# A change to a kernel

A Trainium2 kernel in raw Bass. Each change is traced through the code before it is run; then its result is given, and at the end why.

## The inputs

From the reference program:

~~~python
kernel_name = 'mk_gnn_resnorm_d2_gnn_r32_d3fb3a'
~~~

The reference program's inputs, by name, type and shape:

~~~text
x: float32 [3125, 128]
src: int32 [103125]
dst: int32 [103125]
edge_attr_64: float32 [103125, 64]
edge_weight: float32 [103125]
L1_gnn_W_node: float32 [128, 128]
L1_gnn_W_edge: float32 [128, 64]
L1_gnn_a: float32 [4, 96]
~~~

## The kernel

This version passes the check below. Parts that the changes do not touch are left out, as marked.

~~~python
from contextlib import ExitStack
import numpy as np
import concourse.bass as bass
from concourse import mybir
F32, BF16, F16, I32, I16 = (mybir.dt.float32, mybir.dt.bfloat16, mybir.dt.float16, mybir.dt.int32, mybir.dt.int16)
ALU, ACT = mybir.AluOpType, mybir.ActivationFunctionType
AX = mybir.AxisListType
P = 128
N, D, E, DE = 3125, 128, 103125, 64
H, HD = 4, 32
NB = -(-N // P)
NL = N - (NB - 1) * P
NP = NB * P
RS = 112
SH = 31
HE = SH * P
NH = -(-E // HE)
NG = NH // 2
SG = 2 * SH
NT = NH * SH
LP, LU = divmod(E - (NH - 1) * HE, SH)
RW = -(-E // P)
RF, RL = divmod(E, RW)
LAYERS = 3
GW = D + 2 * H
MW = D + H + 1
TBL = NP + 2 * P
EPS = 1e-5
BANK = 512
BPB = BANK // P
U = 64
HP = U // 2
W1, WR = 375, 275
assert W1 * WR == E and RF == P - 1 and RL >= U
HIP = NB + 1
REC = 6
NCH = -(-NB // 4)
PC = 5
NPC = NB // PC
RING = 6
UNITS = [(k, u, min(2, SH - u)) for k in range(2) for u in range(0, SH, 2)]
CHUNKS = [UNITS[i:i + BPB] for i in range(0, len(UNITS), BPB)]
NC = len(CHUNKS)
NE = NG * NC
EPRE = 3 * NC
EPB = 4
ER = 4
DR = 5
RR = 3
LB = 4
SETS = U // 4
UP = float(2 ** 14)
FAR = -float(2 ** 127)
GONE = 3.0e38
TPG = 5
SPH = -(-SH // TPG)
CUT = (0, 12, 24, 25)
assert NE - EPRE == EPB * 20 and NPC * PC == NB
def build(nc, x, src, dst, edge_attr, edge_weight, w_node, w_edge, att, out):
    ctx = ExitStack()
    def dram(name, shape, dt):
        return nc.dram_tensor(name, shape, dt, kind="Internal").ap()
    rec_d = dram("rec_d", (P * RW + U, REC), BF16)
    adj = dram("adj", (NB, P, HIP * P), F32)
    lh_d = dram("lh_d", (NB, P, 2 * U * 2), BF16)
    slp = dram("slp", (2, NT, P), BF16)
    z_d = dram("z_d", (E + U, H), F32)
    g_x = [dram(f"g_x{l}", (TBL, D), F32) for l in range(LAYERS + 1)]
    g_h, g_max, g_sum = dram("g_h", (TBL, GW), F32), dram("g_max", (TBL, H), F32), dram("g_sum", (TBL, MW), F32)
    with ctx:
        def sb(name, shape, dt, c=ctx):
            return c.enter_context(nc.sbuf_tensor(name, shape, dt))
        ident, ones = sb("ident", [P, P], F32), sb("ones", [P, P], F32)
        iota_lo, iota_hi = sb("iota_lo", [P, P], BF16), sb("iota_hi", [P, HIP], BF16)
        Jb, J16 = sb("Jb", [P, U], BF16), sb("J16", [P, U], F16)
        lane, dnode = sb("lane", [P, 1], F32), sb("dnode", [P, NB], F32)
        far = sb("far", [P, H, NB], BF16)
        acat, wn, we2 = sb("acat", [P, 3, H], F32), sb("wn", [P, D], F32), sb("we2", [P, 2, DE], F32)
        wext, wedge = sb("wext", [P, GW], F32), sb("wedge", [P, 2 * H], F32)
        st = sb("st", [P, 4, NB], F32)
        junk = sb("junk", [P, D], F32)
        bad, flag = sb("bad", [P, 3], F32), sb("flag", [P, 1], I32)
        off = sb("off", [P, NB], I32)
        negb = sb("negb", [P, NB, U], BF16)
        sdst = sb("sdst", [P, NB, H], F32)
        Tp, tps = sb("Tp", [P, 3, H, NB], BF16), sb("tps", [P, 2, BPB, H], F32)
# ... lines 87 to 90 left out
        with ExitStack() as early:
# ... lines 92 to 108 left out
            with ExitStack() as c:
                L = [sb(f"L{i}", [P, HP, P], BF16, c) for i in range(LB)]
# ... lines 111 to 113 left out
                Z = sb("Z", [P, 2, 5, P], BF16, c)
                dup = sb("dup", [P, 3, 5, U, 2], BF16, c)
                rows = [sb(f"rows{i}", [P, 8, BPB, P], F32, c) for i in range(2)]
        with ExitStack() as c:
            pieces = sb("pieces", [P, RING, PC, BANK], F32, c)
            yT, x1T = sb("yT", [P, 2, BANK], F32, c), sb("x1T", [P, 2, BANK], F32, c)
            xb = sb("xb", [P, NB, D], F32, c)
            src_t = sb("src_t", [P, NT], I32, c)
            lohi_i, lohi_f = sb("lohi_i", [P, 2, NT], I32, c), sb("lohi_f", [P, 2, NT], F32, c)
            slt = sb("slt", [P, 2, 7, P], BF16, c)
            lob, hib = sb("lob", [P, 4, HE], BF16, c), sb("hib", [P, 3, HE], BF16, c)
            sel = sb("sel", [P, 2, SH, H], F32, c)
        with ExitStack() as c:
            g_w = sb("g_w", [P, NT], F32, c)
            g_back = sb("g_back", [P, LAYERS, NB, D], F32, c)
            g_x1T = sb("g_x1T", [P, P], F32, c)
            hx = sb("hx", [P, NB, GW], F32, c)
            g_src, g_dst = sb("g_src", [P, NT], I32, c), sb("g_dst", [P, NT], I32, c)
            g_ki, g_so = sb("g_ki", [P, 2], I32, c), sb("g_so", [P, 1], I32, c)
            g_key = sb("g_key", [P, 4], F32, c)
# ... lines 134 to 150 left out
            am2, ex = sb("am2", [P, 2, H, U], F32, c), sb("ex", [P, 2, H, U], F32, c)
            Z16 = sb("Z16", [P, 2, 2, H, P], F16, c)
            wdup = sb("wdup", [P, 2, 2 * H, U, 2], F16, c)
            mx, sm = sb("mx", [P, 2, H], F32, c), sb("sm", [P, 3, H], F32, c)
            fm, fe = sb("fm", [P, 2, 2, H], F32, c), sb("fe", [P, 2, 2, H], F32, c)
            miss = sb("miss", [P, NB], F32, c)
            scale = sb("scale", [P, NB, H], F32, c)
            oT, on = sb("oT", [P, P], F32, c), sb("on", [P, D], F32, c)
        bank = [ctx.enter_context(nc.psum_tensor(f"bank{i}", [P, BANK], F32)) for i in range(8)]
        names = """consts clears ld_f ld_d ld_s ld_w ld_wt ld_x ea0 ea1 diag_ready fb_ps fb_sb bad_sb bad_ps flag_ready
            wp1 wp2 wp3 wr1 wr2 ints rec_out rowi_ready dr0 dr1 dr2 dr3 dr4 dr_used off_ready wt_ps wt_sb
            eaT_ps eaT_sb eaT_used elog_sb
            recs0 recs1 recs2 z_dve z_act clean j_ps dup_sb dup0 dup1 dup2 lh_ready oct_ps oct_sb adj0 adj1
            ld_st ld_sc lohi_sb lohi_ps slt_sb slp_out pc0 pc1 pc2 pc3 pc4 pc5 pc_used yT_sb yt_ps xb_sb y3_sb less_ready squares
            var_ready std_ready x1_ready x1T_ps x1T_sb h_ps h_sb part_ready
            bc0 bc1 bc2 bc3 bh0 bh1 bh2 lt_ready p4_ps p4_sb  z_ready z_out z_pad pad_out
            zr0 zr1 zr2 lhd0 lhd1 lhd2 s1_sb e_sb zhi_sb zlo_sb q_ps wdup_sb hx_ready set_ps set_sb pr_ps oT_sb t_ps fin_sb y_sb outs scale_sb
            g_init g_ld g_zeroed g_x0 g_keys g_bc g_in0 g_in1 g_in2 g_in3 g_in4 g_armed g_msgs g_arg g_ex g_tot g_news g_out
            g_done g_back g_hr g_fin g_emn g_x1 g_T g_Ts g_h g_hs""".split()
        s = {n: ctx.enter_context(nc.semaphore(n)) for n in names}
        e_rows = lambda t: t[0:RF * RW].rearrange("(r w) -> r w", w=RW)
        e_rest = lambda t: t[RF * RW:E].rearrange("(r w) -> r w", r=1)
        i16 = lambda a: a.bitcast(I16).rearrange("p (n k) -> p n k", k=2)[:, :, 0]
        ANY_LAYERS = [("spmm", g_x[l], g_x[l + 1], 2) for l in range(LAYERS)]
        ANY_ATT = [("max", g_h, g_max, 3), ("sum", g_h, g_sum, 3)]
        passes = ANY_LAYERS + ANY_ATT
        def edge_tiles(eng, tiles, edges, signal):
            full = NH - 1
            split = lambda a: a.rearrange("p (h u) -> p h u", u=SH)
            eng.dma_start(split(tiles)[:, 0:full, :],
                          edges[0:full * HE].rearrange("(h p u) -> p h u", p=P, u=SH)).then_inc(signal, 16)
            last = edges[full * HE:E]
            eng.dma_start(tiles[0:LP, full * SH:NT], last[0:LP * SH].rearrange("(p u) -> p u", u=SH)).then_inc(signal, 16)
            eng.dma_start(tiles[LP:LP + 1, full * SH:full * SH + LU],
                          last[LP * SH:LP * SH + LU].rearrange("(o u) -> o u", o=1)).then_inc(signal, 16)
        def blocks_of(c):
            return range(4 * c, min(NB, 4 * c + 4))
        block = ctx.enter_context(nc.Block())
        @block.sync
        def _(sp):
            sp.wait_ge(s["clears"], 4)
            firsts = dst[0:E].rearrange("(r w) -> r w", w=W1)[:, 0:1]
            for k in range(3):
                r0, r1 = k * P, min(WR, (k + 1) * P)
                sp.dma_start(fcol[0:r1 - r0, k:k + 1], firsts[r0:r1, :], allow_slow_non_contiguous=True).then_inc(s["ld_f"], 16)
            def load_rows(a, t, n):
                sp.dma_start(a[0:RS, 0:RW], e_rows(t)[0:RS, :]).then_inc(s[n], 16)
                sp.dma_start(a[RS:RF, 0:RW], e_rows(t)[RS:RF, :]).then_inc(s[n], 16)
                sp.dma_start(a[RF:RF + 1, 0:RL], e_rest(t)).then_inc(s[n], 16)
            load_rows(dst_h, dst, "ld_d")
            sp.dma_start(dst_h[0:RS, RW:RW + U], e_rows(dst)[1:RS + 1, 0:U]).then_inc(s["ld_d"], 16)
            sp.dma_start(dst_h[RS:RF - 1, RW:RW + U], e_rows(dst)[RS + 1:RF, 0:U]).then_inc(s["ld_d"], 16)
            sp.dma_start(dst_h[RF - 1:RF, RW:RW + U], e_rest(dst)[:, 0:U]).then_inc(s["ld_d"], 16)
            load_rows(w_r, edge_weight, "ld_w")
            load_rows(src_r, src, "ld_s")
            for h in range(H):
                sp.dma_start(acat[h * HD:(h + 1) * HD, :, h], att[h, :].rearrange("(k d) -> d k", k=3),
                             allow_slow_non_contiguous=True).then_inc(s["ld_wt"], 16)
            sp.dma_start(wn[:, :], w_node).then_inc(s["ld_wt"], 16)
            for k in range(2):
                sp.dma_start(we2[:, k, :], w_edge).then_inc(s["ld_wt"], 16)
            def load_attr(g):
                buf, last = g % 2, g == NG - 1
                view = edge_attr[g * (SG * P):g * (SG * P) + (HE if last else SG * P), :]\
                    .rearrange("(k p u) d -> k p (u d)", p=P, u=SH)
                for k in range(1 if last else 2):
                    sp.dma_start(ea[:, buf, k, :, :].rearrange("p u d -> p (u d)"), view[k]).then_inc(s[f"ea{buf}"], 16)
                if last:
                    rest = edge_attr[(NH - 1) * HE:E, :]
                    sp.dma_start(ea[0:LP, buf, 1, :, :].rearrange("p u d -> p (u d)"),
                                 rest[0:LP * SH, :].rearrange("(p u) d -> p (u d)", u=SH)).then_inc(s[f"ea{buf}"], 16)
                    sp.dma_start(ea[LP:LP + 1, buf, 1, 0:LU, :].rearrange("p u d -> p (u d)"),
                                 rest[LP * SH:LP * SH + LU, :].rearrange("(o u) d -> o (u d)", o=1)).then_inc(s[f"ea{buf}"], 16)
            load_attr(0)
            load_attr(1)
            sp.wait_ge(s["consts"], 4)
            sp.dma_start(xs[:, 0:NB - 1, :], x[0:(NB - 1) * P, :].rearrange("(b p) d -> p b d", p=P)).then_inc(s["ld_x"], 16)
            for r0, r1 in ((0, 48), (48, NL)):
                sp.dma_start(xs[r0:r1, NB - 1, :], x[(NB - 1) * P + r0:(NB - 1) * P + r1, :]).then_inc(s["ld_x"], 16)
            sp.dma_start(rec_d[P * RW:P * RW + U, :].rearrange("(o u) f -> o (u f)", o=1), zrec[0:1, :]).then_inc(s["rec_out"], 16)
            sp.wait_ge(s["wp3"], 1)
# ... lines 232 to 237 left out
            def store_dup(j):
                sp.wait_ge(s["dup_sb"], j + 1)
                sp.dma_start(lh_d[j, :, :], dup[:, j % 3, 0:2, :, :].rearrange("p q u k -> p (q u k)")).then_inc(s[f"dup{j % 3}"], 16)
# ... lines 241 to 256 left out
                                         rows[j % 2][r0:r0 + HIP, :, :, :].rearrange("i o v n -> i (o v) n")).then_inc(s[f"adj{j % 2}"], 16)
            def load_piece(n):
                c, q = n // NPC % NCH, n % NPC
                if n >= RING:
                    sp.wait_ge(s["pc_used"], n - RING + 1)
                w = len(blocks_of(c)) * P
                sp.dma_start(pieces[:, n % RING, :, 0:w], adj[q * PC:(q + 1) * PC, :, c * BANK:c * BANK + w].rearrange("j p n -> p j n"))\
                    .then_inc(s[f"pc{n % RING}"], 16)
            def load_half(h):
                b, d = h % 4, h % 3
                if h >= 4:
                    sp.wait_ge(s["p4_ps"], (h - 3) * SPH)
                sp.dma_start(lob[:, b, :], slp[0, h * SH:(h + 1) * SH, :].rearrange("(o t) e -> o (t e)", o=1)
                             .broadcast_to([P, HE])).then_inc(s[f"bc{b}"], 16)
                if h >= 3:
                    sp.wait_ge(s["p4_ps"], (h - 2) * SPH)
                sp.dma_start(hib[:, d, :], slp[1, h * SH:(h + 1) * SH, :].rearrange("(o t) e -> o (t e)", o=1)
                             .broadcast_to([P, HE])).then_inc(s[f"bh{d}"], 16)
            def layers():
                sp.wait_ge(s["elog_sb"], NG)
                sp.wait_ge(s["adj0"], 64 * (NB - NB // 2))
                sp.wait_ge(s["adj1"], 64 * (NB // 2))
                for k in range(3):
                    sp.wait_ge(s[f"dup{k}"], 16 * len(range(k, NB, 3)))
                for n in range(RING):
                    load_piece(n)
                sp.wait_ge(s["ld_sc"], 1)
                edge_tiles(sp, src_t[:, :], src, s["ld_st"])
                for n in range(RING, RING + 5):
                    load_piece(n)
                sp.wait_ge(s["slt_sb"], 14)
                for k in range(2):
                    for q in range(7):
                        r = min(P, NT - q * P)
                        sp.dma_start(slp[k, q * P:q * P + r, :], slt[0:r, k, q, :]).then_inc(s["slp_out"], 16)
                for n in range(RING + 5, LAYERS * NCH * NPC - 12):
                    load_piece(n)
                sp.wait_ge(s["slp_out"], 16 * 14)
                for h in range(3):
                    load_half(h)
                for n in range(LAYERS * NCH * NPC - 12, LAYERS * NCH * NPC):
                    load_piece(n)
            def store_half(h):
                sp.wait_ge(s["z_ready"], h + 1)
                a = elog[:, h * SH:(h + 1) * SH, :]
                n = P if h < NH - 1 else LP
                sp.dma_start(z_d[h * HE:h * HE + n * SH, :].rearrange("(p u) f -> p (u f)", u=SH),
                             a[0:n, :, :].rearrange("p u f -> p (u f)")).then_inc(s["z_out"], 16)
                if h == NH - 1:
                    sp.dma_start(z_d[E - LU:E, :].rearrange("(o u) f -> o (u f)", o=1),
                                 a[LP:LP + 1, 0:LU, :].rearrange("p u f -> p (u f)")).then_inc(s["z_out"], 16)
            def scores():
                sp.wait_ge(s["z_pad"], 1)
                sp.dma_start(z_d[E:E + U, :].rearrange("(o u) f -> o (u f)", o=1),
                             sel[0:1, 0:2, :, :].rearrange("p k u h -> p (k u h)")[:, 0:U * 2].rearrange("p (o n) -> p o n", o=1)
                             .broadcast_to([1, 2, U * 2])).then_inc(s["pad_out"], 16)
                for h in range(NH):
                    if h + 3 < NH:
                        load_half(h + 3)
                    store_half(h)
            def attention():
                for j in range(NB):
                    if j >= 3:
                        sp.wait_ge(s["hx_ready"], 2 * (j - 2))
                    else:
                        sp.wait_ge(s["z_out"], 16 * (NH + 1))
                    sp.dma_start(lhd[:, j % 3, :, :, :].rearrange("p q u k -> p (q u k)"), lh_d[j, :, :]).then_inc(s[f"lhd{j % 3}"], 16)
                for k in range(3):
# ... lines 325 to 331 left out
            def any_path():
# ... lines 333 to 341 left out
                for t in g_x + [g_h, g_max, g_sum]:
                    w = t.shape[1]
                    sp.dma_start(t.rearrange("(p r) w -> p r w", p=P), g_zero[:, 0:w].rearrange("p (o w) -> p o w", o=1)
                                 .broadcast_to([P, TBL // P, w])).then_inc(s["g_zeroed"], 16)
                sp.wait_ge(s["g_zeroed"], 16 * (LAYERS + 4))
                sp.wait_ge(s["ld_x"], 48)
                sp.dma_start(g_x[0][0:NP, :].rearrange("(b p) d -> p b d", p=P), xs[:, :, :]).then_inc(s["g_x0"], 16)
                sp.wait_ge(s["g_done"], LAYERS * NT + 1)
                for l in range(LAYERS):
                    sp.dma_start(g_back[:, l, :, :], g_x[l + 1][0:NP, :].rearrange("(b p) d -> p b d", p=P)).then_inc(s["g_back"], 16)
                sp.wait_ge(s["g_hs"], NB)
                sp.dma_start(g_h[0:NP, :].rearrange("(b p) d -> p b d", p=P), hx[:, :, :]).then_inc(s["g_hr"], 16)
                sp.wait_ge(s["g_done"], len(passes) * NT + 1)
                sp.wait_ge(s["g_hr"], 16)
                sp.dma_start(g_num[:, :, :], g_sum[0:NP, :].rearrange("(b p) d -> p b d", p=P)).then_inc(s["g_fin"], 16)
# ... lines 357 to 360 left out
                sp.wait_ge(s["outs"], 32)
            sp.wait_ge(s["flag_ready"], 1)
            plain = sp.value_load(flag[0:1, 0:1], min_val=0, max_val=1)
            with sp.If(plain):
# ... lines 365 to 371 left out
        def _(pool):
            pool.iota(dst_h[:, :], pattern=[[1, RW + U]], base=4000, channel_multiplier=0).then_inc(s["clears"], 1)
            pool.memset(fcol[:, :], 5000).then_inc(s["clears"], 1)
            pool.memset(acat[:, :, :], 0.0).then_inc(s["clears"], 1)
            pool.memset(w_r[:, :], 0.0)
            pool.memset(src_r[:, :], 0).then_inc(s["clears"], 1)
            c = s["consts"]
            pool.memset(ident[:, :], 0.0).then_inc(c, 1)
            pool.memset(ones[:, :], 1.0).then_inc(c, 1)
            pool.memset(xs[:, NB - 1, :], 0.0).then_inc(c, 1)
            pool.memset(zrec[:, :], 0.0).then_inc(c, 1)
            pool.memset(Jb[:, :], 0.0).then_inc(c, 1)
            pool.memset(far[:, :, :], FAR).then_inc(c, 1)
            pool.wait_ge(c, 6)
            pool.affine_select(out=ident[:, :], in_=ident[:, :], compare_op=ALU.not_equal, fill=1.0, base=0,
                               pattern=[[-1, P]], channel_multiplier=1).then_inc(c, 1)
            pool.iota(dnode[:, :], pattern=[[P, NB]], base=0, channel_multiplier=1,
                      allow_small_or_imprecise_dtypes=True).then_inc(c, 1)
            pool.iota(lane[:, :], pattern=[[0, 1]], base=0, channel_multiplier=1,
                      allow_small_or_imprecise_dtypes=True).then_inc(c, 1)
            pool.iota(iota_lo[:, :], pattern=[[1, P]], base=0, channel_multiplier=0,
                      allow_small_or_imprecise_dtypes=True).then_inc(c, 1)
            pool.iota(iota_hi[:, :], pattern=[[1, HIP]], base=0, channel_multiplier=0,
                      allow_small_or_imprecise_dtypes=True).then_inc(c, 1)
            turned = Jb[:, :].rearrange("p (o c v) -> p o c v", c=2, v=BPB)
            steps = [[-BPB, 8], [-HP, 2], [-1, BPB]]
            pool.affine_select(out=turned, in_=turned, compare_op=ALU.not_equal, fill=1.0, base=0,
                               pattern=steps, channel_multiplier=1).then_inc(c, 1)
            pool.affine_select(out=far[:, :, :], in_=far[:, :, :], compare_op=ALU.not_equal, fill=0.0, base=0,
                               pattern=[[0, H], [-1, NB]], channel_multiplier=1).then_inc(c, 1)
            pool.wait_ge(c, 13)
            pool.affine_select(out=turned, in_=turned, compare_op=ALU.not_equal, fill=1.0, base=-U,
                               pattern=steps, channel_multiplier=1).then_inc(c, 1)
            pool.wait_ge(c, 14)
            pool.tensor_copy(J16[:, :], Jb[:, :]).then_inc(c, 1)
            pool.wait_ge(s["rowi_ready"], 1)
            rows = dst.rearrange("(r w) -> r w", w=W1)
            for j in range(NB):
                if j >= DR:
                    pool.wait_ge(s["dr_used"], j - DR + 1)
                pool.indirect_dma_start(out=drow[:, j % DR, :], out_offset=None, in_=rows,
                                        in_offset=bass.IndirectOffsetOnAxis(ap=rowi[:, j:j + 1], axis=0)).then_inc(s[f"dr{j % DR}"], 16)
            def adjacency():
                pool.wait_ge(s["off_ready"], 1)
                pool.wait_ge(s["rec_out"], 32)
                for j in range(NB):
                    if j >= RR:
                        pool.wait_ge(s["z_dve"], j - RR + 1)
                        pool.wait_ge(s["z_act"], j - RR + 1)
                    pool.indirect_dma_start(out=recs[:, j % RR, :, :].rearrange("p u f -> p (u f)"), out_offset=None, in_=rec_d,
                                            in_offset=bass.IndirectOffsetOnAxis(ap=off[:, j:j + 1], axis=0))\
                        .then_inc(s[f"recs{j % RR}"], 16)
            def attention():
                pool.wait_ge(s["z_out"], 16 * (NH + 1))
                for j in range(NB):
                    if j >= 3:
                        pool.wait_ge(s["s1_sb"], j - 2)
                    pool.indirect_dma_start(out=zr[:, j % 3, :, :].rearrange("p u f -> p (u f)"), out_offset=None, in_=z_d,
                                            in_offset=bass.IndirectOffsetOnAxis(ap=off[:, j:j + 1], axis=0))\
                        .then_inc(s[f"zr{j % 3}"], 16)
            def any_tiles(k):
                kind, table, result, gathers = passes[k]
                n0 = k * NT
                with pool.Fori(0, NT) as t:
                    pool.wait_ge(s["g_keys"], t + (n0 + 1))
                    pool.sem_inc(s["g_armed"], 1)
                    def gather(rows, t_, col, w):
                        pool.indirect_dma_start(out=rows[:, 0:w], out_offset=None, in_=t_,
                                                in_offset=bass.IndirectOffsetOnAxis(ap=g_ki[:, col:col + 1], axis=0))\
                            .then_inc(s[f"g_in{k}"], 16)
# ... lines 442 to 449 left out
                    pool.indirect_dma_start(out=result, out_offset=bass.IndirectOffsetOnAxis(ap=g_so[:, 0:1], axis=0),
                                            in_=g_new[:, 0:result.shape[1]], in_offset=None).then_inc(s["g_out"], 16)
                    pool.wait_ge(s["g_out"], t * 16 + (n0 + 1) * 16)
                    pool.sem_inc(s["g_done"], 1)
            def any_path():
# ... lines 455 to 466 left out
                pool.affine_select(out=g_low[:, :], in_=g_low[:, :], compare_op=ALU.is_ge, fill=0.0, base=-1,
                                   pattern=[[-1, P]], channel_multiplier=1).then_inc(g, 1)
                pool.sem_inc(s["g_done"], 1)
                pool.wait_ge(s["g_x0"], 16)
# ... lines 471 to 473 left out
                for k in range(LAYERS, len(passes)):
                    any_tiles(k)
            pool.wait_ge(s["flag_ready"], 1)
            plain = pool.value_load(flag[0:1, 0:1], min_val=0, max_val=1)
            with pool.If(plain):
# ... lines 479 to 483 left out
        def _(pe):
            pe.wait_ge(s["consts"], 15)
            pe.wait_ge(s["ld_wt"], 16 * (H + 3))
            pe.transpose(bank[0][:, 0:D], wn[:, :], ident[:, :])
            pe.matmul(bank[1][:, 0:2 * H], wn[:, :], acat[:, 0:2, :].rearrange("p k h -> p (k h)"), start=True, stop=True)
# ... lines 489 to 519 left out
            def turn_records(j):
                pe.wait_ge(s["z_dve"], j + 1)
                pe.wait_ge(s["z_act"], j + 1)
                if j >= 1:
                    pe.wait_ge(s["dup_sb"], j)
                else:
                    pe.wait_ge(s["wt_sb"], 1)
                for q in range(5):
                    m = pe.matmul(bank[2][:, q * U:(q + 1) * U], Z[:, j % 2, q, :], Jb[:, :], start=True, stop=True)
                m.then_inc(s["j_ps"], 1)
# ... lines 530 to 562 left out
            def chunk_turned(l, c):
                n = l * NCH + c
                pe.wait_ge(s["yT_sb"], n + 1)
                if 2 <= n < 2 * NCH + 2:
                    pe.wait_ge(s["xb_sb"], n - 1)
                elif n >= 2:
                    pe.wait_ge(s["y3_sb"], n - 2 * NCH - 1)
                for k, b in enumerate(blocks_of(c)):
                    m = pe.transpose(bank[2 + n % 2][:, k * P:(k + 1) * P], yT[:, n % 2, k * P:(k + 1) * P], ident[:, :])
                m.then_inc(s["yt_ps"], 1)
            def x1_turned(c):
                pe.wait_ge(s["x1_ready"], c + 1)
                if c >= 1:
                    pe.wait_ge(s["x1T_sb"], c)
                for k, b in enumerate(blocks_of(c)):
                    m = pe.transpose(bank[4][:, k * P:(k + 1) * P], xs[:, b, :], ident[:, :])
                m.then_inc(s["x1T_ps"], 1)
            def node_products(c):
                pe.wait_ge(s["x1T_sb"], c + 1)
                if c >= 1:
                    pe.wait_ge(s["h_sb"], c)
                for k, b in enumerate(blocks_of(c)):
                    m = pe.matmul(bank[5 + k // 2][:, k % 2 * GW:(k % 2 + 1) * GW], x1T[:, c % 2, k * P:(k + 1) * P], wext[:, :],
                                  start=True, stop=True)
                m.then_inc(s["h_ps"], 1)
            def layers():
                for l in range(LAYERS):
                    cur = (xs, xa, xb)[l]
                    for c in range(NCH):
                        n = l * NCH + c
                        w = len(blocks_of(c)) * P
                        if n >= 2:
                            pe.wait_ge(s["yT_sb"], n - 1)
                        for q in range(NPC):
                            i = n * NPC + q
                            if n == 0 and q == 0:
                                pe.wait_ge(s["ld_x"], 48)
                                pe.wait_ge(s["oct_sb"], 8 * NB)
                            if l and c == 0 and q == 0:
                                chunk_turned(l - 1, NCH - 1)
                                pe.wait_ge(s["xb_sb"], l * NCH)
                            pe.wait_ge(s[f"pc{i % RING}"], 16 * (i // RING + 1))
                            for k in range(PC):
                                b = q * PC + k
                                rhs = pieces[:, i % RING, k, 0:w]
                                m = pe.matmul(bank[n % 2][:, 0:w], cur[:, b, :], rhs, start=(b == 0), stop=(b == NB - 1))
                            m.then_inc(s["pc_used"], 1)
                            if q == 0 and c >= 1:
                                chunk_turned(l, c - 1)
                            if q == 1 and l == 2 and c >= 2:
                                node_products(c - 2)
                            if q == 3 and l == 2 and c >= 1:
                                x1_turned(c - 1)
                            if q == 2 and l == 0 and c == 1:
                                turn_sources()
                chunk_turned(2, NCH - 1)
                node_products(NCH - 2)
                x1_turned(NCH - 1)
                node_products(NCH - 1)
            def turn_sources():
                pe.wait_ge(s["lohi_sb"], 1)
                for k in range(2):
                    for q in range(7):
                        n = k * 7 + q
                        r = min(P, NT - q * P)
                        if n >= 4:
                            pe.wait_ge(s["slt_sb"], n - 3)
                        pe.transpose(bank[4 + n % 4][0:r, 0:P], lohi_f[:, k, q * P:q * P + r], ident[:, :]).then_inc(s["lohi_ps"], 1)
            def scores():
# ... lines 632 to 634 left out
                for h in range(NH):
                    pe.wait_ge(s["lt_ready"], h + 1)
                    for t0 in range(0, SH, TPG):
                        if i >= 6:
                            pe.wait_ge(s["p4_sb"], i - 5)
                        for t in range(t0, min(SH, t0 + TPG)):
                            o = bank[i % 6][:, (t - t0) * H * NB:(t - t0 + 1) * H * NB]
                            for k in range(3):
                                pe.matmul(o, lob[:, h % 4, t * P:(t + 1) * P], Tp[:, k, :, :].rearrange("p h i -> p (h i)"),
                                          start=(k == 0), stop=False)
                            m = pe.matmul(o, hib[:, h % 3, t * P:(t + 1) * P], far[:, :, :].rearrange("p h i -> p (h i)"),
                                          start=False, stop=True)
                        m.then_inc(s["p4_ps"], 1)
                        i += 1
            def turn_weights(j):
                pe.wait_ge(s["zhi_sb"], j + 1)
                pe.wait_ge(s["zlo_sb"], j + 1)
                if j >= 1:
                    pe.wait_ge(s["wdup_sb"], j)
                if j >= 3:
                    pe.wait_ge(s["fin_sb"], j - 2)
                for q in range(2 * H):
                    m = pe.matmul(bank[6][:, q * U:(q + 1) * U], Z16[:, j % 2, q // H, q % H, :], J16[:, :], start=True, stop=True)
                m.then_inc(s["q_ps"], 1)
# ... lines 659 to 672 left out
            def product(j, lo, hi):
                if lo == 0:
                    pe.wait_ge(s["set_sb"], 16 * (j + 1))
                    if j >= 1:
                        pe.wait_ge(s["oT_sb"], j)
                for i in range(lo, hi):
                    for h in range(H):
                        m = pe.matmul(bank[7][h * HD:(h + 1) * HD, 0:P], xa[:, i, h * HD:(h + 1) * HD], Att[j % 2][:, h * NB + i, :],
                                      start=(i == 0), stop=(i == NB - 1), tile_position=(0, h * HD))
                if hi == NB:
                    m.then_inc(s["pr_ps"], 1)
            def turn_result(j):
                pe.wait_ge(s["oT_sb"], j + 1)
                pe.wait_ge(s["wdup_sb"], min(NB, j + 3))
                if j >= 1:
                    pe.wait_ge(s["fin_sb"], j)
                pe.transpose(bank[6][:, 0:P], oT[:, :], ident[:, :]).then_inc(s["t_ps"], 1)
            def attention():
                pe.wait_ge(s["p4_sb"], NH * SPH)
                turn_weights(0)
                for j in range(NB + 2):
# ... lines 694 to 777 left out
            def split_records(j):
                act.wait_ge(s[f"recs{j % RR}"], 16 * (j // RR + 1))
                act.wait_ge(s["clean"], 1)
                if j >= 2:
                    act.wait_ge(s["j_ps"], j - 1)
                for d in range(2):
                    rows = slice(d * U, (d + 1) * U)
                    m = act.copy(Z[rows, j % 2, 0:2, d * U:(d + 1) * U], recs[rows, j % RR, :, 0:2].rearrange("p u f -> p f u"))
                m.then_inc(s["z_act"], 1)
            def duplicate(j):
                act.wait_ge(s["j_ps"], j + 1)
                if j >= 3:
                    act.wait_ge(s["lh_ready"], 2 * (j - 2))
                    act.wait_ge(s[f"dup{j % 3}"], 16 * (j // 3))
                act.copy(dup[:, j % 3, :, :, :].rearrange("p q u k -> p (q u) k"),
                         bank[2][:, 0:5 * U].rearrange("p (n o) -> p n o", o=1).broadcast_to([P, 5 * U, 2])).then_inc(s["dup_sb"], 1)
            def octet(n, o):
                j, hf = divmod(n, 2)
                m = 4 * n + o
                if hf == 0 and o == 0 and j >= 2:
                    act.wait_ge(s[f"adj{j % 2}"], 64 * (j // 2))
                act.wait_ge(s["oct_ps"], m + 1)
                act.copy(rows[j % 2][0:U + 2 * HIP, hf * 4 + o, :, :].rearrange("p v n -> p (v n)"), bank[m % 2][0:U + 2 * HIP, :])\
                    .then_inc(s["oct_sb"], 1)
# ... lines 802 to 824 left out
            def chunk_evacuated(n):
                w = len(blocks_of(n % NCH)) * P
                act.wait_ge(s["pc_used"], (n + 1) * NPC)
                if n == 0:
                    act.wait_ge(s["adj0"], 64 * (NB - NB // 2))
                    act.wait_ge(s["adj1"], 64 * (NB // 2))
                if n >= 2:
                    act.wait_ge(s["yt_ps"], n - 1)
                act.copy(yT[:, n % 2, 0:w], bank[n % 2][:, 0:w]).then_inc(s["yT_sb"], 1)
            def sources_turned():
                for n in range(14):
                    k, q = divmod(n, 7)
                    r = min(P, NT - q * P)
                    act.wait_ge(s["lohi_ps"], n + 1)
                    act.copy(slt[0:r, k, q, :], bank[4 + n % 4][0:r, 0:P]).then_inc(s["slt_sb"], 1)
            def squares_of(c):
                act.wait_ge(s["less_ready"], c + 1)
                for b in blocks_of(c):
                    m = act.activation(junk[:, :], xs[:, b, :], ACT.Square, bias=st[:, 0, b:b + 1], accum_out=st[:, 1, b:b + 1])
                    act.drain()
                act.sem_inc(s["squares"], 1)
                bs = blocks_of(c)
                act.wait_ge(s["var_ready"], c + 1)
                act.activation(st[:, 2, bs[0]:bs[-1] + 1], st[:, 1, bs[0]:bs[-1] + 1], ACT.Sqrt).then_inc(s["std_ready"], 1)
            def x1_turned(c):
                w = len(blocks_of(c)) * P
                act.wait_ge(s["x1T_ps"], c + 1)
                if c >= 2:
                    act.wait_ge(s["h_ps"], c - 1)
                act.copy(x1T[:, c % 2, 0:w], bank[4][:, 0:w]).then_inc(s["x1T_sb"], 1)
            def nodes_out(c):
                act.wait_ge(s["h_ps"], c + 1)
                if c >= 2:
                    act.wait_ge(s["part_ready"], c - 1)
                bs = blocks_of(c)
                for k in range(0, len(bs), 2):
                    n = min(2, len(bs) - k)
                    hp = bank[5 + k // 2][:, 0:n * GW].rearrange("p (b n) -> p b n", b=n)
                    act.copy(xa[:, bs[k]:bs[k] + n, :], hp[:, :, 0:D])
                    m = act.copy(sc8[:, c % 2, k:k + n, :], hp[:, :, D:GW])
                m.then_inc(s["h_sb"], 1)
            def layers():
                for n in range(2 * NCH):
                    if n == 1:
                        sources_turned()
                    chunk_evacuated(n)
                    act.wait_ge(s["yt_ps"], n + 1)
                    bs = blocks_of(n % NCH)
                    act.copy((xa, xb)[n // NCH][:, bs[0]:bs[-1] + 1, :].rearrange("p b d -> p (b d)"),
                             bank[2 + n % 2][:, 0:len(bs) * P]).then_inc(s["xb_sb"], 1)
                for c in range(NCH):
                    chunk_evacuated(2 * NCH + c)
                    if c >= 2:
                        nodes_out(c - 2)
                    squares_of(c)
                    x1_turned(c)
                nodes_out(NCH - 2)
                nodes_out(NCH - 1)
# ... lines 883 to 895 left out
            def duplicate_weights(j):
                act.wait_ge(s["q_ps"], j + 1)
                if j >= 2:
                    act.wait_ge(s["hx_ready"], 2 * (j - 1))
                act.copy(wdup[:, j % 2, :, :, :].rearrange("p q u k -> p (q u) k"),
                         bank[6][:, :].rearrange("p (n o) -> p n o", o=1).broadcast_to([P, BANK, 2])).then_inc(s["wdup_sb"], 1)
            def weights_set(j, q):
                i = 16 * j + q
                if q == 0 and j >= 2:
                    act.wait_ge(s["pr_ps"], j - 1)
                act.wait_ge(s["set_ps"], i + 1)
                p0 = q % 2 * HP + q // 2 * BPB
                o = Att[j % 2][:, :, :].rearrange("p i (d q) -> p d i q", d=2)[:, :, :, p0:p0 + BPB]
                for d in range(2):
                    m = act.copy(o[:, d, :, :], bank[i % 3 * 2 + d][:, 0:4 * H * NB].rearrange("p (q i) -> p i q", q=4))
                m.then_inc(s["set_sb"], 1)
            def result_evacuated(j):
                act.wait_ge(s["pr_ps"], j + 1)
                if j >= 1:
                    act.wait_ge(s["t_ps"], j)
                act.copy(oT[:, :], bank[7][:, 0:P]).then_inc(s["oT_sb"], 1)
            def last_norm(k):
                act.wait_ge(s["less_ready"], NCH + k + 1)
                for b in range(CUT[k], CUT[k + 1]):
                    act.activation(junk[:, :], xs[:, b, :], ACT.Square, bias=st[:, 0, b:b + 1], accum_out=st[:, 1, b:b + 1])
                    act.drain()
                act.sem_inc(s["squares"], 1)
                act.wait_ge(s["var_ready"], NCH + k + 1)
                act.activation(st[:, 2, CUT[k]:CUT[k + 1]], st[:, 1, CUT[k]:CUT[k + 1]], ACT.Sqrt).then_inc(s["std_ready"], 1)
# ... lines 925 to 971 left out
        def _(dve):
# ... lines 973 to 987 left out
            dve.tensor_tensor(bad[:, 2:3], bad[:, 0:1], bad[:, 1:2], ALU.add).then_inc(s["bad_sb"], 1)
# ... lines 989 to 997 left out
            dve.tensor_tensor(wt[:, 1, :], wt[:, 0, :], rec[:, :, 3], ALU.subtract).then_inc(s["wr2"], 1)
            dve.wait_ge(s["fb_sb"], 1)
            for j in range(NB):
                dve.tensor_scalar(pj[:, j % 2, 0:WR], fbs[:, :], dnode[:, j:j + 1], 0.0, ALU.is_lt, ALU.add, accum_out=nrow[:, j:j + 1])
# ... lines 1002 to 1004 left out
            dve.tensor_copy(rowi[:, :], rowf[:, :]).then_inc(s["rowi_ready"], 1)
            dve.wait_ge(s["bad_ps"], 1)
            dve.tensor_scalar(flag[:, :], bank[4][:, 0:1], 0.0, None, ALU.is_equal)
            dve.drain()
            dve.sem_inc(s["flag_ready"], 1)
# ... lines 1010 to 1033 left out
            def spread(a, n):
                return a.rearrange("p u (o k) -> p u o k", o=1).broadcast_to([a.shape[0], HP, n, 2])
# ... lines 1036 to 1067 left out
                mask_records(1)
                for j in range(NB):
                    if j + 2 < NB:
                        mask_records(j + 2)
                    one_hots(2 * j)
                    one_hots(2 * j + 1)
            def sources():
                dve.wait_ge(s["adj0"], 64 * (NB - NB // 2))
                dve.wait_ge(s["adj1"], 64 * (NB // 2))
                dve.memset(src_t[:, (NH - 1) * SH:NT], 0).then_inc(s["ld_sc"], 1)
                dve.wait_ge(s["ld_st"], 48)
                dve.tensor_single_scalar(lohi_i[:, 0, :], src_t[:, :], P - 1, op=ALU.bitwise_and)
                dve.tensor_single_scalar(lohi_i[:, 1, :], src_t[:, :], 7, op=ALU.arith_shift_right)
                dve.drain()
                dve.tensor_copy(lohi_f[:, :, :], lohi_i[:, :, :]).then_inc(s["lohi_sb"], 1)
            def lanes(h):
                dve.wait_ge(s[f"bc{h % 4}"], 16 * (h // 4 + 1))
                dve.tensor_scalar(lob[:, h % 4, :], lob[:, h % 4, :], lane[:, 0:1], None, ALU.is_equal)
                dve.wait_ge(s[f"bh{h % 3}"], 16 * (h // 3 + 1))
                dve.tensor_scalar(hib[:, h % 3, :], hib[:, h % 3, :], lane[:, 0:1], None, ALU.is_equal)\
                    .then_inc(s["lt_ready"], 1)
            def layers():
                sources()
                dve.wait_ge(s["xb_sb"], NCH)
                for b in range(NB):
                    dve.scalar_tensor_tensor(out=xs[:, b, :], in0=xs[:, b, :], scalar=2.0, in1=xa[:, b, :], op0=ALU.mult, op1=ALU.add)
                dve.drain()
                for c in range(NCH):
                    dve.wait_ge(s["xb_sb"], NCH + c + 1)
                    for b in blocks_of(c):
                        dve.tensor_tensor(xs[:, b, :], xs[:, b, :], xb[:, b, :], ALU.add)
                dve.drain()
                for c in range(NCH):
                    bs = blocks_of(c)
                    less, var, std, inv = (st[:, k, bs[0]:bs[-1] + 1] for k in range(4))
                    dve.wait_ge(s["yt_ps"], 2 * NCH + c + 1)
                    for k, b in enumerate(bs):
                        m = dve.scalar_tensor_tensor(out=xs[:, b, :], in0=bank[2 + c % 2][:, k * P:(k + 1) * P], scalar=1.0,
                                                     in1=xs[:, b, :], op0=ALU.mult, op1=ALU.add, accum_out=st[:, 0, b:b + 1])
                    m.then_inc(s["y3_sb"], 1)
                    dve.drain()
                    dve.tensor_scalar(less, less, -1.0 / D, None, ALU.mult).then_inc(s["less_ready"], 1)
                    dve.wait_ge(s["squares"], c + 1)
                    dve.tensor_scalar(var, var, 1.0 / D, EPS, ALU.mult, ALU.add).then_inc(s["var_ready"], 1)
                    dve.wait_ge(s["std_ready"], c + 1)
                    dve.reciprocal(inv, std)
                    dve.drain()
                    for b in bs:
                        m = dve.tensor_scalar(xs[:, b, :], xs[:, b, :], st[:, 0, b:b + 1], st[:, 3, b:b + 1], ALU.add, ALU.mult)
                    m.then_inc(s["x1_ready"], 1)
                    if c >= 1:
                        source_parts(c - 1)
                    if c == NCH - 2:
                        lanes(0)
                        lanes(1)
                source_parts(NCH - 1)
# ... lines 1124 to 1141 left out
            def scores():
                dve.memset(sel[:, :, :, :], 0.0)
                dve.drain()
                dve.sem_inc(s["z_pad"], 1)
                i = 0
                for h in range(NH):
                    if h + 2 < NH:
                        lanes(h + 2)
                    if h < 2:
                        dve.wait_ge(s["pad_out"], 16)
                    for t0 in range(0, SH, TPG):
                        n = min(SH, t0 + TPG) - t0
                        dve.wait_ge(s["p4_ps"], i + 1)
                        dve.tensor_reduce(sel[:, h % 2, t0:t0 + n, :], bank[i % 6][:, 0:n * H * NB].rearrange("p (t h i) -> p t h i", t=n, h=H),
                                          AX.X, ALU.max).then_inc(s["p4_sb"], 1)
                        i += 1
                    dve.drain()
                    dve.tensor_tensor(elog[:, h * SH:(h + 1) * SH, :], elog[:, h * SH:(h + 1) * SH, :], sel[:, h % 2, :, :], ALU.add)\
                        .then_inc(s["z_ready"], 1)
            def logits_of(j):
                v = j % 2
# ... lines 1163 to 1223 left out
            def finish(j):
                dve.wait_ge(s["t_ps"], j + 1)
                dve.tensor_tensor(on[:, :].rearrange("p (h d) -> p h d", h=H), bank[6][:, 0:P].rearrange("p (h d) -> p h d", h=H),
                                  scale[:, j, :].rearrange("p (h o) -> p h o", o=1).broadcast_to([P, H, HD]), ALU.mult).then_inc(s["fin_sb"], 1)
                dve.drain()
                dve.scalar_tensor_tensor(out=xs[:, j, :], in0=on[:, :], scalar=1.0, in1=xs[:, j, :], op0=ALU.mult, op1=ALU.add,
                                         accum_out=st[:, 0, j:j + 1])
                dve.drain()
            def last_norm(k):
                b0, b1 = CUT[k], CUT[k + 1]
                less, var, std, inv = (st[:, i, b0:b1] for i in range(4))
                dve.tensor_scalar(less, less, -1.0 / D, None, ALU.mult).then_inc(s["less_ready"], 1)
                dve.wait_ge(s["squares"], NCH + k + 1)
                dve.tensor_scalar(var, var, 1.0 / D, EPS, ALU.mult, ALU.add).then_inc(s["var_ready"], 1)
                dve.wait_ge(s["std_ready"], NCH + k + 1)
                dve.reciprocal(inv, std)
                dve.drain()
                for b in range(b0, b1):
                    dve.tensor_scalar(xs[:, b, :], xs[:, b, :], st[:, 0, b:b + 1], st[:, 3, b:b + 1], ALU.add, ALU.mult)\
                        .then_inc(s["y_sb"], 1)
# ... lines 1244 to 1404 left out
INPUTS = ["x", "src", "dst", "edge_attr_64", "edge_weight", "L1_gnn_W_node", "L1_gnn_W_edge", "L1_gnn_a"]
def kernel(**inputs):
# ... lines 1407 to 1410 left out
    for name in INPUTS:
        a = np.ascontiguousarray(inputs[name])
        arrays[f"in_{name}"] = a
        args.append(nc.dram_tensor(f"in_{name}", a.shape, mybir.dt.from_np(a.dtype), kind="ExternalInput").ap())
    out = nc.dram_tensor("out", (N, D), F32, kind="ExternalOutput").ap()
# ... lines 1416 to 1419 left out
~~~

## The check

Each version is built for the chip and then run in the instruction-level simulator with its race detector on. The run must end, and the outputs must be finite and agree with the reference within bounds. A version can fail by a data race, a semaphore race, a deadlock, NaN or inf, wrong values, a read of memory that it has not written, or a refusal by the build. The simulator fills memory that was never written with NaN and refuses most reads of bytes that still belong to an earlier tile.

## Change 1, to the kernel above

~~~diff
--- before.py
+++ after.py
@@ -54,6 +54,7 @@
 GONE = 3.0e38
 TPG = 5
 SPH = -(-SH // TPG)
+TG = -(-SH // 4)
 CUT = (0, 12, 24, 25)
 assert NE - EPRE == EPB * 20 and NPC * PC == NB
 def build(nc, x, src, dst, edge_attr, edge_weight, w_node, w_edge, att, out):
@@ -74,7 +75,8 @@
         iota_lo, iota_hi = sb("iota_lo", [P, P], BF16), sb("iota_hi", [P, HIP], BF16)
         Jb, J16 = sb("Jb", [P, U], BF16), sb("J16", [P, U], F16)
         lane, dnode = sb("lane", [P, 1], F32), sb("dnode", [P, NB], F32)
-        far = sb("far", [P, H, NB], BF16)
+        far = sb("far", [P, 4, H, NB], BF16)
+        lane_h, lane_i = sb("lane_h", [P, 1], F32), sb("lane_i", [P, 2], I32)
         acat, wn, we2 = sb("acat", [P, 3, H], F32), sb("wn", [P, D], F32), sb("we2", [P, 2, DE], F32)
         wext, wedge = sb("wext", [P, GW], F32), sb("wedge", [P, 2 * H], F32)
         st = sb("st", [P, 4, NB], F32)
@@ -121,7 +123,7 @@
             src_t = sb("src_t", [P, NT], I32, c)
             lohi_i, lohi_f = sb("lohi_i", [P, 2, NT], I32, c), sb("lohi_f", [P, 2, NT], F32, c)
             slt = sb("slt", [P, 2, 7, P], BF16, c)
-            lob, hib = sb("lob", [P, 4, HE], BF16, c), sb("hib", [P, 3, HE], BF16, c)
+            lob, hib = sb("lob", [P, 4, HE], BF16, c), sb("hib", [P, 4, TG, P], BF16, c)
             sel = sb("sel", [P, 2, SH, H], F32, c)
         with ExitStack() as c:
             g_w = sb("g_w", [P, NT], F32, c)
@@ -157,13 +159,13 @@
             scale = sb("scale", [P, NB, H], F32, c)
             oT, on = sb("oT", [P, P], F32, c), sb("on", [P, D], F32, c)
         bank = [ctx.enter_context(nc.psum_tensor(f"bank{i}", [P, BANK], F32)) for i in range(8)]
-        names = """consts clears ld_f ld_d ld_s ld_w ld_wt ld_x ea0 ea1 diag_ready fb_ps fb_sb bad_sb bad_ps flag_ready
+        names = """lane_set consts clears ld_f ld_d ld_s ld_w ld_wt ld_x ea0 ea1 diag_ready fb_ps fb_sb bad_sb bad_ps flag_ready
             wp1 wp2 wp3 wr1 wr2 ints rec_out rowi_ready dr0 dr1 dr2 dr3 dr4 dr_used off_ready wt_ps wt_sb
             eaT_ps eaT_sb eaT_used elog_sb
             recs0 recs1 recs2 z_dve z_act clean j_ps dup_sb dup0 dup1 dup2 lh_ready oct_ps oct_sb adj0 adj1
             ld_st ld_sc lohi_sb lohi_ps slt_sb slp_out pc0 pc1 pc2 pc3 pc4 pc5 pc_used yT_sb yt_ps xb_sb y3_sb less_ready squares
             var_ready std_ready x1_ready x1T_ps x1T_sb h_ps h_sb part_ready
-            bc0 bc1 bc2 bc3 bh0 bh1 bh2 lt_ready p4_ps p4_sb  z_ready z_out z_pad pad_out
+            bc0 bc1 bc2 bc3 bh0 bh1 bh2 bh3 lt_ready p4_ps p4_sb  z_ready z_out z_pad pad_out
             zr0 zr1 zr2 lhd0 lhd1 lhd2 s1_sb e_sb zhi_sb zlo_sb q_ps wdup_sb hx_ready set_ps set_sb pr_ps oT_sb t_ps fin_sb y_sb outs scale_sb
             g_init g_ld g_zeroed g_x0 g_keys g_bc g_in0 g_in1 g_in2 g_in3 g_in4 g_armed g_msgs g_arg g_ex g_tot g_news g_out
             g_done g_back g_hr g_fin g_emn g_x1 g_T g_Ts g_h g_hs""".split()
@@ -263,15 +265,15 @@
                 sp.dma_start(pieces[:, n % RING, :, 0:w], adj[q * PC:(q + 1) * PC, :, c * BANK:c * BANK + w].rearrange("j p n -> p j n"))\
                     .then_inc(s[f"pc{n % RING}"], 16)
             def load_half(h):
-                b, d = h % 4, h % 3
+                b = h % 4
                 if h >= 4:
                     sp.wait_ge(s["p4_ps"], (h - 3) * SPH)
                 sp.dma_start(lob[:, b, :], slp[0, h * SH:(h + 1) * SH, :].rearrange("(o t) e -> o (t e)", o=1)
                              .broadcast_to([P, HE])).then_inc(s[f"bc{b}"], 16)
-                if h >= 3:
-                    sp.wait_ge(s["p4_ps"], (h - 2) * SPH)
-                sp.dma_start(hib[:, d, :], slp[1, h * SH:(h + 1) * SH, :].rearrange("(o t) e -> o (t e)", o=1)
-                             .broadcast_to([P, HE])).then_inc(s[f"bh{d}"], 16)
+                for v in range(4):
+                    n = len(range(v, SH, 4))
+                    sp.dma_start(hib[32 * v:32 * v + 32, b, 0:n, :], slp[1, h * SH + v:h * SH + v + 4 * n - 3:4, :]
+                                 .rearrange("(o t) e -> o t e", o=1).broadcast_to([32, n, P])).then_inc(s[f"bh{b}"], 16)
             def layers():
                 sp.wait_ge(s["elog_sb"], NG)
                 sp.wait_ge(s["adj0"], 64 * (NB - NB // 2))
@@ -381,7 +383,11 @@
             pool.memset(xs[:, NB - 1, :], 0.0).then_inc(c, 1)
             pool.memset(zrec[:, :], 0.0).then_inc(c, 1)
             pool.memset(Jb[:, :], 0.0).then_inc(c, 1)
-            pool.memset(far[:, :, :], FAR).then_inc(c, 1)
+            pool.memset(far[:, :, :, :], 0.0).then_inc(s["lane_set"], 1)
+            pool.wait_ge(s["lane_set"], 1)
+            for v in range(4):
+                m = pool.memset(far[32 * v:32 * v + 32, v, :, :], FAR)
+            m.then_inc(c, 1)
             pool.wait_ge(c, 6)
             pool.affine_select(out=ident[:, :], in_=ident[:, :], compare_op=ALU.not_equal, fill=1.0, base=0,
                                pattern=[[-1, P]], channel_multiplier=1).then_inc(c, 1)
@@ -397,8 +403,12 @@
             steps = [[-BPB, 8], [-HP, 2], [-1, BPB]]
             pool.affine_select(out=turned, in_=turned, compare_op=ALU.not_equal, fill=1.0, base=0,
                                pattern=steps, channel_multiplier=1).then_inc(c, 1)
-            pool.affine_select(out=far[:, :, :], in_=far[:, :, :], compare_op=ALU.not_equal, fill=0.0, base=0,
-                               pattern=[[0, H], [-1, NB]], channel_multiplier=1).then_inc(c, 1)
+            for v in range(4):
+                a = far[32 * v:32 * v + 32, v, :, :]
+                m = pool.affine_select(out=a, in_=a, compare_op=ALU.not_equal, fill=0.0, base=0,
+                                       pattern=[[0, H], [-1, NB]], channel_multiplier=1)
+            m.then_inc(c, 1)
+            pool.iota(lane_i[:, 0:1], pattern=[[0, 1]], base=0, channel_multiplier=1).then_inc(s["lane_set"], 1)
             pool.wait_ge(c, 13)
             pool.affine_select(out=turned, in_=turned, compare_op=ALU.not_equal, fill=1.0, base=-U,
                                pattern=steps, channel_multiplier=1).then_inc(c, 1)
@@ -642,7 +652,7 @@
                             for k in range(3):
                                 pe.matmul(o, lob[:, h % 4, t * P:(t + 1) * P], Tp[:, k, :, :].rearrange("p h i -> p (h i)"),
                                           start=(k == 0), stop=False)
-                            m = pe.matmul(o, hib[:, h % 3, t * P:(t + 1) * P], far[:, :, :].rearrange("p h i -> p (h i)"),
+                            m = pe.matmul(o, hib[:, h % 4, t // 4, :], far[:, t % 4, :, :].rearrange("p h i -> p (h i)"),
                                           start=False, stop=True)
                         m.then_inc(s["p4_ps"], 1)
                         i += 1
@@ -1074,7 +1084,14 @@
             def sources():
                 dve.wait_ge(s["adj0"], 64 * (NB - NB // 2))
                 dve.wait_ge(s["adj1"], 64 * (NB // 2))
-                dve.memset(src_t[:, (NH - 1) * SH:NT], 0).then_inc(s["ld_sc"], 1)
+                dve.memset(hib[:, :, :, :], 0.0)
+                dve.wait_ge(s["lane_set"], 2)
+                dve.tensor_single_scalar(lane_i[:, 1:2], lane_i[:, 0:1], 31, op=ALU.bitwise_and)
+                dve.drain()
+                dve.tensor_copy(lane_h[:, :], lane_i[:, 1:2])
+                dve.memset(src_t[:, (NH - 1) * SH:NT], 0)
+                dve.drain()
+                dve.sem_inc(s["ld_sc"], 1)
                 dve.wait_ge(s["ld_st"], 48)
                 dve.tensor_single_scalar(lohi_i[:, 0, :], src_t[:, :], P - 1, op=ALU.bitwise_and)
                 dve.tensor_single_scalar(lohi_i[:, 1, :], src_t[:, :], 7, op=ALU.arith_shift_right)
@@ -1083,8 +1100,8 @@
             def lanes(h):
                 dve.wait_ge(s[f"bc{h % 4}"], 16 * (h // 4 + 1))
                 dve.tensor_scalar(lob[:, h % 4, :], lob[:, h % 4, :], lane[:, 0:1], None, ALU.is_equal)
-                dve.wait_ge(s[f"bh{h % 3}"], 16 * (h // 3 + 1))
-                dve.tensor_scalar(hib[:, h % 3, :], hib[:, h % 3, :], lane[:, 0:1], None, ALU.is_equal)\
+                dve.wait_ge(s[f"bh{h % 4}"], 64 * (h // 4 + 1))
+                dve.tensor_scalar(hib[:, h % 4, :, :], hib[:, h % 4, :, :], lane_h[:, 0:1], None, ALU.is_equal)\
                     .then_inc(s["lt_ready"], 1)
             def layers():
                 sources()
~~~

### Trace

1. Hunks in order.
- `TG = -(-SH // 4)` = 8.
- `far` becomes [P, 4, H, NB]; new `lane_h` (F32) and `lane_i` (I32, two columns).
- `hib` goes from [P, 3, HE] to [P, 4, TG, P].
- New semaphores `lane_set` and `bh3`.
- `load_half`: slot `b = h % 4` for `hib`, four DMAs of 32 partitions each on `bh{b}`; the wait `p4_ps >= (h - 2) * SPH` is removed.
- Pool: `far` is zeroed, then four memsets of `FAR` by quadrant, with one increment of `consts` on the last.
- Pool: four `affine_select` on quadrants of `far`, one increment on the last; an iota into `lane_i[:, 0:1]` increments `lane_set`.
- PE `scores`: operands `hib[:, h % 4, t // 4, :]` and `far[:, t % 4, :, :]`.
- DVE `sources`: memset of `hib`, computation of `lane_h`, and `ld_sc` now raised after a drain.
- DVE `lanes`: wait `bh{h % 4} >= 64 * (h // 4 + 1)`, compare with `lane_h`.

2. Sizes. HE = 3968, NH = 26, NT = 806, NB = 25, SPH = 7. `hib` shrinks from 3·3968·2 = 23808 bytes to 4·8·128·2 = 8192 bytes per partition. `far` grows from 200 to 800 bytes, and the two lane tensors add little. The third scope shrinks by far more than the persistent tensors grow; the totals of the other scopes cannot be formed because allocations are left out.

3. DMA indices. For v = 0, 1, 2, n = 8 and the slice is `h*31+v : h*31+v+29 : 4`, eight rows v, v+4, …, v+28. For v = 3, n = 7 and the slice ends at offset 3+25 = 28, giving rows 3 to 27. At h = 25, v = 2 the end is 775+31 = 806 = NT, inside `slp`. Each destination starts at partition 0, 32, 64 or 96, and each element is named once. Only the source repeats.

4. Values. Tile t lies in quadrant t % 4, column t // 4. Partition p of `hib` becomes 1 where the high index equals p & 31. `far[:, v]` is zero outside quadrant v, so the other quadrants' one-hots add 0. Inside quadrant v, partition 32v+r must be 0 at i = r and `FAR` elsewhere. That needs the channel index of `affine_select` to count from the start of the slice. The Trainium skill does not say whether it does; if it counted absolute partitions, quadrants 1 to 3 would hold no zero and values would be wrong. This stays an open risk. The high index is at most 3124 >> 7 = 24, below 32. The matmul operands keep K = 128, M = 128, N = 100, all bf16.

5. Unwritten bytes of `hib`. Is `hib[96:128, b, 7, :]` read without a write? No DMA fills it, since n = 7 for v = 3. `lanes` reads it, and so do the matmuls for t = 28 to 30. `dve.memset(hib[:, :, :, :], 0.0)` writes it first. Repeated `is_equal` leaves 0 or 1 there, and `far[96:128, 0..2]` is zero, so the product is 0. The memset follows the waits on `adj0` and `adj1`, the same waits that guard `src_t`. At its new size `hib` sits after `lob`, far beyond the printed start of the scope; the early tensors under it are partly left out. SP issues the `hib` DMAs after `sp.wait_ge(s["ld_sc"], 1)`, which is raised after the drain that covers the memset.

6. Slot reuse. For h ≥ 4 the remaining wait is `p4_ps >= (h - 3) * 7`. At h = 4 this is 7, all groups of half 0, the previous user of slot 0. At h = 25 it is 154, halves 0 to 21, and slot 1 was last used by half 21. PE read that half after `lt_ready`, so the DVE compare is covered too. `bh{b}` gains 64 per load: h = 0 waits for 64, h = 5 for 128 on `bh1`, h = 25 for 448 = 7 loads. The next load on a slot is issued only after PE consumed the slot, so no later increment can fill the count. Progress: `lanes(h + 2)` needs `load_half(h + 2)`, issued in SP trip h − 1 under `p4_ps >= (h - 1) * 7`, a weaker demand than before, so no cycle forms.

7. `lane_set`. The memset raises it to 1 and Pool waits for 1 before the `FAR` memsets. The iota is issued after that wait and raises it to 2, which DVE waits for. Both waits are met by one set of increments only. On DVE the `bitwise_and` writes column 1, a drain follows, the copy reads it, and a second drain precedes any use of `lane_h`.

8. `consts` counts. Six increments come before `wait_ge(c, 6)`, seven more before `wait_ge(c, 13)`, and the total is 15 as before. `sp.wait_ge(s["consts"], 4)` now meets four increments that precede the Pool wait on `lane_set`, which if anything narrows which increments can meet it.

9. Are the four `FAR` memsets all covered by one increment? Only the memset with v = 3 (partitions 96 to 127) carries `then_inc(c, 1)`. After `pool.wait_ge(c, 6)` the select with v = 0 reads and writes `far[0:32, 0]`, which the memset with v = 0 wrote with no increment of its own. The Trainium skill, page "GPSIMD Engine Reference", warns that consecutive Pool instructions are no barrier between the Q7 cores. It also states that core k serves partitions 16k to 16k+15, that each core's queue is in order in effect (a core starts the next instruction once its share of the last is done), and that an instruction completes only when all eight cores have signalled, idle cores included. Memset v and select v touch the same partitions and so the same two cores. Completion of memset 3 needs cores 0 to 5 to have reached it, which is after their share of memsets 0 to 2. The increment on the last one therefore stands for all four.

10. The same question for the selects. Select 3 raises `consts`, and PE starts with `pe.wait_ge(s["consts"], 15)`, long before `scores` reads `far`. By the completion rule of step 9, selects 0 to 2 were finished by their cores before select 3 could complete. The four memsets and the four selects write disjoint partitions and disjoint columns, so neighbours do not overlap. The zeroing memset overlaps all of them and is closed by `pool.wait_ge(s["lane_set"], 1)`.

11. Legality of new DVE operands. The bf16 memset and the compare are SBUF only. The compare has one tensor input and one F32 pointer scalar, both starting at partition 0. The I32 `bitwise_and` has equal input and output types. Pool touches no PSUM and its slices start at multiples of 32.

12. Weighing. No fault is certain on the printed lines. Slot reuse, semaphore counts and the unwritten corner of `hib` each close on a quoted line. Two risks remain: the channel origin of the sliced `affine_select` (wrong values), and the single increment behind four Pool writes of `far` (a data race if the detector is stricter than the completion rule). The riskiest new access is select 0 on `far[0:32, 0]`, closed by `m.then_inc(c, 1)` with `pool.wait_ge(c, 6)`. The version is expected to pass.

Verdict before the run: it passes the check (chance of passing: 66 in 100).

### Result

The version failed with a data race.

~~~text
RaceCondition: Serialization hazard (Pool instruction with Q7 core 2 reading SBUF partitions 32-47 then Pool instruction with Q7 core 0 reading SBUF partitions 32-47): the earlier instruction is Pool instruction #26 and engine Pool is only synchronized with Pool instructions through #20 when the current instruction issues; two Q7 cores both reading, or both writing, the same 16 SBUF partitions at the same time can corrupt data and hang the Pool engine (seen on trn2 hardware). Make the Pool engine wait for the earlier instruction's completion before it issues the current one.
Earlier instruction:
I-891 :  PL TensorScalarAffineSelect out=[dt.bfloat16@Jb_set:[[64, 128], [1, 64]]] in=[R[Pool_val_1065353216_892], dt.bfloat16@Jb_set:[[64, 128], [1, 64]]] base=0 pattern=[[-4, 8], [-32, 2], [-1, 4]] channel_multiplier=1 compare_op=AluOpType.not_equal fill_value=nan  update:S[consts]++1
Current instruction:
I-895 :  PL TensorScalarAffineSelect out=[dt.bfloat16@far_set+12900:[[400, 32], [1, 100]]] in=[R[Pool_zero], dt.bfloat16@far_set+12900:[[400, 32], [1, 100]]] base=0 pattern=[[0, 4], [-1, 25]] channel_multiplier=1 compare_op=AluOpType.not_equal fill_value=nan 
~~~

## Trying a fix

The message names the select on `Jb` (I-891, Pool #26), whose core 2 reads partitions 32-47, and I-895, the `far` select with v = 1 (12900 = 32*400 + 100), whose core 0 reads them. Cores count from the operand's start partition, so each quadrant slice uses cores 0 and 1. The changed `for v in range(4):` selects follow full-height instructions with no wait; Pool is synchronized only through #20. The same slip follows them: `pool.iota(lane_i[:, 0:1], ...)` writes all 128 partitions with no wait after the selects. A repair must drain Pool on both sides. Twelve `consts` increments precede the selects, so a wait for 12 closes the front; the iota belongs behind the existing wait for 13. The `FAR` memsets already stand between waits.

~~~diff
--- before.py
+++ after.py
@@ -404,4 +404,5 @@
             pool.affine_select(out=turned, in_=turned, compare_op=ALU.not_equal, fill=1.0, base=0,
                                pattern=steps, channel_multiplier=1).then_inc(c, 1)
+            pool.wait_ge(c, 12)
             for v in range(4):
                 a = far[32 * v:32 * v + 32, v, :, :]
@@ -409,6 +410,6 @@
                                        pattern=[[0, H], [-1, NB]], channel_multiplier=1)
             m.then_inc(c, 1)
+            pool.wait_ge(c, 13)
             pool.iota(lane_i[:, 0:1], pattern=[[0, 1]], base=0, channel_multiplier=1).then_inc(s["lane_set"], 1)
-            pool.wait_ge(c, 13)
             pool.affine_select(out=turned, in_=turned, compare_op=ALU.not_equal, fill=1.0, base=-U,
                                pattern=steps, channel_multiplier=1).then_inc(c, 1)
~~~

The wait for 12 completes the `Jb` select before cores 0 and 1 take partitions 32-127, and the wait for 13 completes the `far` selects before the iota. Quadrant selects touch disjoint partitions among themselves. Counts stay 6, 12, 13, 14 and 15, and no wait needs a later increment. What remains is the channel origin of the sliced select, and the `hib` memset, which may overlap an early tensor in left-out lines. Chance of passing: 77 in 100.

The patched version passed the check.

The run confirms that a wait for 12 before the sliced selects and the iota behind the wait for 13 close the fault; the patched version was not run on a chip. It cures the fault and gives up overlap between neighbouring Pool instructions. The moved iota was not tested alone. "A repair must drain Pool on both sides" holds only while the selects stay sliced. The forecast's `hib` overlap rests on left-out lines.

## Why change 1 failed

The rule that decides the case comes from the message: two Q7 cores may not both read, or both write, one group of 16 partitions without a wait between them, whatever the tensor.

In the kernel before the change, the `Jb` select was followed just as closely by the `far` select. Both spanned all 128 partitions, so each core kept its own group. The message reports corruption and hangs seen on trn2.

The trace in hindsight. No step compared the sliced selects with the full-height Pool instructions next to them. Step 10 said the writes cover "disjoint partitions and disjoint columns, so neighbours do not overlap", looking only inside `far`; it missed the select before the loop and the iota after it.

Step 9 assumed that cores follow absolute partitions ("cores 0 to 5"). Counted from the start of each slice, all four memsets and all four selects fall to cores 0 and 1. Step 11 took "slices start at multiples of 32" as enough. In the printed lines these were the first Pool compute operands not starting at partition 0.

Step 8's counts stand: five `consts` increments precede the `lane_set` wait, and four of them meet SP's wait. The patched version keeps the sliced selects and its values pass, so the channel-origin risk of step 4 did not come true in the simulator. The single increment named in step 12 was not what the message reported. Step 12 also called select 0 the riskiest access, but select 0 starts at partition 0; the select reported is v = 1.

To carry over. When a change brings together Pool compute instructions whose operands start at different partitions, count the cores of each from its own start partition. Where two different cores would both read, or both write, one group of 16 partitions, in any tensor, check for a completion wait between the two instructions.
